# A change to a kernel

A Trainium2 kernel in raw Bass. Each change is traced through the code before it is run; then its result is given, and at the end why.

## The inputs

From the reference program:

~~~python
kernel_name = 'mk_decoder_preln_d4_seqx_r8_9bbc5f'
~~~

The reference program's inputs, by name, type and shape:

~~~text
x: float32 [8, 128, 128]
ctx_2048: float32 [8, 120, 256]
mask_BxS2_if0: int32 [8, 120]
mask_BxS2_ik0: int32 [8, 120]
L0_attn_W_Q: float32 [128, 128]
L0_attn_W_K: float32 [128, 128]
L0_attn_W_V: float32 [128, 128]
L0_attn_W_O: float32 [128, 128]
L0_xattn_W_in: float32 [128, 128]
L0_xattn_b_in: float32 [128]
L0_xattn_g_res: float32 [128]
L0_xattn_g_init: float32 [256]
L0_ffn_gate_w: float32 [128, 8]
L0_ffn_gate_b: float32 [8]
L0_ffn_w1: float32 [8, 128, 512]
L0_ffn_b1: float32 [8, 512]
L0_ffn_w2: float32 [8, 512, 128]
L0_ffn_b2: float32 [8, 128]
L1_attn_ln1_g: float32 [128]
L1_attn_ln1_b: float32 [128]
L1_attn_ln2_g: float32 [128]
L1_attn_ln2_b: float32 [128]
L1_attn_W1: float32 [128, 512]
L1_attn_b1: float32 [512]
L1_attn_W2: float32 [512, 128]
L1_attn_b2: float32 [128]
L1_xattn_b: float32 [1]
L1_ffn_router_w: float32 [8, 128]
L1_ffn_router_b: float32 [8]
L1_ffn_lang_w: float32 [4, 128]
L1_ffn_lang_b: float32 [4]
L1_ffn_w1: float32 [8, 128, 512]
L1_ffn_b1: float32 [8, 512]
L1_ffn_w2: float32 [8, 512, 128]
L1_ffn_b2: float32 [8, 128]
L2_attn_W_in: float32 [128, 512]
L2_attn_conv_w: float32 [4, 256, 256]
L2_attn_conv_b: float32 [256]
L2_attn_W_x: float32 [256, 96]
L2_attn_W_dt: float32 [64, 256]
L2_attn_b_dt: float32 [256]
L2_attn_A_log: float32 [256, 16]
L2_attn_D: float32 [256]
L2_attn_W_out: float32 [256, 128]
L2_xattn_Wq: float32 [128, 1024]
L2_xattn_Wkv: float32 [256, 2048]
L2_xattn_null_kv: float32 [2, 64]
L2_xattn_Wout: float32 [1024, 128]
L2_xattn_ln_scale: float32 [128]
L2_xattn_ln_bias: float32 [128]
L2_ffn_shared_w1: float32 [256, 128]
L2_ffn_shared_w2: float32 [128, 256]
L2_ffn_expert_w1: float32 [8, 256, 128]
L2_ffn_expert_w2: float32 [8, 128, 256]
L2_ffn_router_w: float32 [8, 128]
L2_ffn_ln_gamma: float32 [128]
L2_ffn_ln_beta: float32 [128]
L3_attn_w_qkv: float32 [128, 384]
L3_attn_w_out: float32 [128, 128]
L3_xattn_W_in: float32 [128, 128]
L3_xattn_b_in: float32 [128]
L3_xattn_g_res: float32 [128]
L3_xattn_g_init: float32 [256]
L3_ffn_Wg: float32 [128, 8]
L3_ffn_bg: float32 [8]
L3_ffn_W1: float32 [8, 128, 512]
L3_ffn_b1: float32 [8, 512]
L3_ffn_W2: float32 [8, 512, 128]
L3_ffn_b2: float32 [8, 128]
~~~

## The kernel

This version passes the check below. Parts that the changes do not touch are left out, as marked.

~~~python
from contextlib import ExitStack
import numpy as np
import concourse.bass as bass
from concourse import mybir
F32 = mybir.dt.float32
F32R = mybir.dt.float32r
BF16 = mybir.dt.bfloat16
I32 = mybir.dt.int32
U16 = mybir.dt.uint16
ACT = mybir.ActivationFunctionType
ALU = mybir.AluOpType
AX = mybir.AxisListType
P = 128
B, S, D = 8, 128, 128
TOK = B * S
M, CTX = 120, 256
LN_EPS = 1e-5
HALF = 512
DEPOOL_EPS = 0.001
NEG = -1e30
PT0, OB, MB = 4, 6, 7
Q_SCALE = float(1.0 / np.sqrt(8.0))
def spin(k, pe, bank, n):
    for _ in range(n):
        pe.matmul(k.ps[:, bank, 0:P], k.ident, k.ident, start=True, stop=True)
class Signal:
    def __init__(self, sem):
        self.sem, self.total = sem, 0
    def take(self, count):
        base = self.total
        self.total += count
        return Share(self.sem, base)
class Share:
    def __init__(self, sem, base):
        self.sem, self.base = sem, base
    def upto(self, n):
        return self.sem, n + self.base
class Chain:
    def __init__(self, eng, sem):
        self.eng, self.sem, self.base, self.n = eng, sem, 0, 0
        self.i, self.per = None, 0
    def step(self, ins):
        ins.then_inc(self.sem, 1)
# ... lines 44 to 50 left out
    def link(self, ins):
        self.step(ins)
        self.settle()
# ... lines 54 to 60 left out
def bcast(ap, axis, n):
    new = ap.unsqueeze(axis)
    shape = list(new.shape)
    shape[axis] = n
    return new.to_broadcast(shape)
class Norm:
    def __init__(self, k, src=None, again=False, eps=LN_EPS, own=""):
        self.k, self.src, self.again, self.eps = k, k.x if src is None else src, again, eps
        self.var_ready = k.sig[own + "var_ready"].take(2)
        self.rstd_ready = k.sig[own + "rstd_ready"].take(2)
        self.xn_ready = k.sig[own + "xn_ready"].take(B)
# ... lines 72 to 79 left out
    def normal(self, dve, h):
        k = self.k
        dve.wait_ge(*self.rstd_ready.upto(h + 1))
        for b in range(4 * h, 4 * h + 4):
            dve.tensor_scalar(k.xn[:, b, :], self.src[:, b, :], k.mv[:, b, 0:1], k.rstd[:, b:b + 1],
                              ALU.subtract, ALU.mult).then_inc(self.xn_ready.sem, 1)
# ... lines 86 to 92 left out
    def power(self, pool, h):
        k, q = self.k, slice(4 * h, 4 * h + 4)
        pool.wait_ge(*self.var_ready.upto(h + 1))
        pool.tensor_tensor(k.rstd[:, q], k.var_eps[:, q], bcast(k.minus_half[:, 0], 1, 4), ALU.pow)\
            .then_inc(self.rstd_ready.sem, 1)
    def pool(self, pool):
        for h in range(2):
            self.power(pool, h)
# ... lines 101 to 106 left out
class Turn:
    def __init__(self, k, norm, banks=(PT0, PT0 + 1), scale=1.0, bias=0.0, padded=None, own=""):
        self.k, self.norm, self.banks = k, norm, banks
        self.scale, self.bias, self.padded = scale, bias, padded
        self.turned = k.sig[own + "x_turned"].take(2)
        self.xT_ready = k.sig[own + "xnT_ready"].take(2)
    def tensor_half(self, pe, h, bank=None, n=0):
        k = self.k
        for b in range(4 * h, 4 * h + 4):
            spin(k, pe, bank, n)
            pe.wait_ge(*self.norm.xn_ready.upto(b + 1))
            t = pe.transpose(k.ps[:, self.banks[h], b % 4 * P:(b % 4 + 1) * P], k.xn[:, b, :], k.ident)
        t.then_inc(self.turned.sem, 1)
    def tensor(self, pe):
        for h in range(2):
            self.tensor_half(pe, h)
    def scalar_half(self, act, h):
        k = self.k
        act.wait_ge(*self.turned.upto(h + 1))
        src, dst = k.ps[:, self.banks[h], :], k.xnT[:, h * HALF:(h + 1) * HALF]
        if self.padded is not None:
            src, dst = src.rearrange("p (b t) -> p b t", t=P), self.padded[:, 4 * h:4 * h + 4, 3:3 + P]
        act.activation(dst, src, ACT.Identity, scale=self.scale, bias=self.bias).then_inc(self.xT_ready.sem, 1)
# ... lines 130 to 132 left out
class Attention:
    STEPS = 2 * B
    def __init__(self, k, norm, turn, kind, setup=None, behind=None):
        self.k, self.norm, self.turn, self.kind = k, norm, turn, kind
        self.setup, self.behind = setup, behind
# ... lines 138 to 142 left out
        self.proj = kind in ("rope", "packed")
# ... lines 144 to 146 left out
        sig = k.sig
# ... lines 148 to 170 left out
    def tensor(self, pe, tail=None):
        k = self.k
# ... lines 173 to 180 stand in the diff
            pe.wait_ge(*self.turned_qk.upto(4))
            self.setup.tensor_rows(pe)
        self.scores(pe, 1)
        if self.setup:
            self.setup.tensor_counts(pe)
# ... lines 186 to 191 stand in the diff
            spin(k, pe, PT0, {"self": 2, "context": 3, "packed": 5}[self.kind])
        for s in range(self.STEPS + 4):
# ... lines 194 to 214 left out
    def project(self, pe):
# ... lines 216 to 218 left out
        for h in range(2):
# ... lines 220 to 223 left out
            pe.wait_ge(*self.turn.xT_ready.upto(h + 1))
# ... lines 225 to 237 left out
    def project_half(self, pe, h):
        k = self.k
        at = slice(h * HALF, (h + 1) * HALF)
        pe.wait_ge(*self.turn.xT_ready.upto(h + 1))
        pe.matmul(k.ps[:, MB if h else 2, :], k.l3_qk[0], k.xnT[:, at], start=True, stop=True).then_inc(self.qk_done.sem, 1)
# ... lines 243 to 250 left out
        pe.matmul(k.ps[:, MB if h else 3, :], k.l3_qk[1], k.xnT[:, at], start=True, stop=True).then_inc(self.qk_done.sem, 1)
# ... lines 252 to 283 left out
    def times_v(self, pe, s):
# ... lines 285 to 287 left out
        if i == 0:
# ... lines 289 to 295 left out
            else:
                pe.wait_ge(*self.turn.xT_ready.upto(1))
        if self.dh == 8:
            order = [(j, j // 2, j % 2) for j in (0, 2, 4, 6, 1, 3, 5, 7)]
        else:
            order = [(j, j, 0) for j in range(4)]
        last = 1 if self.dh == 8 else 0
# ... lines 303 to 306 left out
    def back(self, pe, b):
# ... lines 308 to 311 left out
        else:
            pe.wait_ge(*self.turn.xT_ready.upto(2))
# ... lines 314 to 320 left out
    def turn_outputs(self, pe, b):
# ... lines 322 to 325 left out
        pe.transpose(k.ps[:, MB, 2 * P:3 * P], k.o_tok, k.ident).then_inc(self.ot_done.sem, 1)
# ... lines 327 to 331 left out
    def first_parts(self, dve):
        k = self.k
        if self.kind == "packed":
            self.keys_half(dve, 0)
            dve.wait_ge(*self.q_ready.upto(1))
            dve.wait_ge(*self.turned_qk.upto(2))
        else:
            dve.wait_ge(*self.turn.xT_ready.upto(1))
        self.query_key_parts(dve, k.dchain, 0)
        self.key_blocks(dve, 0)
    def vector(self, dve, after, tail=None):
# ... lines 343 to 359 left out
        behind = 0 if self.kind == "packed" else 2
# ... lines 361 to 389 left out
    def keys_half(self, dve, h):
        k = self.k
        dve.wait_ge(*self.qk_done.upto(2 * h + 2))
        dve.tensor_copy(k.k_all[:, h * HALF:(h + 1) * HALF], k.ps[:, MB if h else 3, :]).then_inc(self.turned_qk.sem, 2)
    def keys(self, dve, h):
        k = self.k
        four = lambda v: v.rearrange("p (b t) -> p b t", t=S)
        for j in range(2):
# ... lines 398 to 402 left out
            dve.tensor_tensor(four(k.terms[h][:, r]), four(k.ps[:, 4 * h + 2 * j + 1, :]),
                              bcast(k.sinT, 1, 4), ALU.mult).then_inc(self.turned_qk.sem, 1)
# ... lines 405 to 425 left out
    def turned_weights(self, dve, s):
# ... lines 427 to 431 left out
        dve.tensor_copy(k.pT[s % 2][0:self.T, :, :].rearrange("t h q -> t (h q)")[:, 0:n],
                        k.ps[0:self.T, PT0:PT0 + 2, :].rearrange("t u n -> t (u n)")[:, 0:n]).then_inc(self.pT_ready.sem, 1)
# ... lines 434 to 443 left out
    def residual(self, dve, b):
        k = self.k
        base, dst = (k.xn, k.r) if self.kind == "self" else (k.x, k.x)
        if self.proj:
            dve.wait_ge(*self.y_done.upto(b + 1))
            src = k.ps[:, MB, 3 * P:4 * P]
        else:
            dve.wait_ge(*self.on_ready.upto(b + 1))
            src = k.o_tok
        dve.tensor_tensor(dst[:, b, :], base[:, b, :], src, ALU.add).then_inc(self.res_done.sem, 1)
    def pool(self, pool, after, first, then=None):
        k, c = self.k, self.k.pchain
        if self.kind != "rope":
            pool.wait_ge(*self.turn.xT_ready.upto(1))
        if self.kind == "packed":
            pool.wait_ge(*self.behind.o_done.upto(self.behind.items))
# ... lines 460 to 496 left out
        after.power(pool, 0)
        pool.wait_ge(*self.s_done.upto(self.STEPS))
# ... lines 499 to 505 stand in the diff
        if b >= 2:
            eng.wait_ge(*self.s_done.upto(2 * b - 2))
        if b == 4:
            eng.wait_ge(*self.turn.xT_ready.upto(2))
# ... lines 510 to 564 left out
    def values(self, act, h):
        k = self.k
        bank = OB if self.kind == "packed" else 2 + h
# ... lines 568 to 586 left out
    def outputs(self, act, b):
# ... lines 588 to 591 left out
        act.activation(k.o_aug, k.ps[:, OB, 0:2 * P], ACT.Copy).then_inc(self.o_ready.sem, 1)
    def outputs_turned(self, act, b):
# ... lines 594 to 597 left out
        act.activation(k.oT, k.ps[:, MB, 2 * P:3 * P], ACT.Copy).then_inc(self.oT_ready.sem, 1)
class Experts:
    def __init__(self, k, norm, turn, kind):
        self.k, self.norm, self.turn, self.kind = k, norm, turn, kind
        self.nf = 2 if kind == "bit" else 4
# ... lines 603 to 607 left out
        else:
            first = ["shared", 0, 1] if kind == "bit" else [0, 1]
            split = 3 if kind == "bit" else 6
            self.order = [(e, h) for h in range(2) for e in first] + [(e, h) for e in range(2, split) for h in range(2)] + \
                [(e, h) for h in range(2) for e in range(split, 8)]
        self.items = len(self.order)
        self.last = [max(n for n, it in enumerate(self.order) if it[1] == h) for h in range(2)]
        self.second_at = {"bit": 2, "dense": 0, "gelu": 1, "gate": 1}.get(kind, 0)
# ... lines 616 to 623 stand in the diff
            self.router_done = sig["ff_router_done"].take(1)
        if kind != "bit":
# ... lines 626 to 636 left out
        if kind in ("gelu", "gate", "bit"):
            self.l_ready = sig["ff_l_ready"].take(2 if kind == "gelu" else 1)
            self.e_ready = sig["ff_e_ready"].take(2 if kind == "gelu" else 1)
    def index(self, e, h):
        return self.order.index((e, h))
    def last_of(self, e):
        return max(self.index(e, h) for h in range(2))
    def sync(self, sp, w1, w2, before=()):
        for other in before:
            sp.wait_ge(*other.o_done.upto(other.items))
        if self.kind == "dense":
            self.load_w1(sp, w1, 1)
            self.load_w2(sp, w2, 1)
            return
        for e in range(2):
            self.load_w1(sp, w1[e], e)
            self.load_w2(sp, w2[e], e)
        for e in range(2, 8):
            sp.wait_ge(*self.w1_split[e % 2].upto(e // 2))
            self.load_w1(sp, w1[e], e)
            sp.wait_ge(*self.o_done.upto(self.last_of(e - 2) + 1))
            self.load_w2(sp, w2[e], e)
    def load_w1(self, sp, w1, e):
        sp.dma_start(self.k.w1[e % 2][:, :], w1).then_inc(self.w1_loaded[e % 2].sem, 16)
    def load_w2(self, sp, w2, e):
        sp.dma_start(self.k.w2[e % 2][:, :, :], w2.rearrange("(c p) d -> p c d", p=P)).then_inc(self.w2_loaded[e % 2].sem, 16)
    def tensor(self, pe, tail=None, beside=None):
        k = self.k
        self.layer1(pe, 0)
        if beside is not None:
            beside(pe, -1)
        for n in range(self.items):
            if n == self.second_at:
                self.turn.tensor_half(pe, 1)
                if self.routed:
                    self.route_logits(pe)
            if self.kind == "dense":
                self.layer2(pe, n)
            if n + 1 < self.items:
                self.layer1(pe, n + 1)
            elif tail is not None:
                tail(pe)
            if beside is not None:
                beside(pe, n)
            if self.kind != "dense":
                self.layer2(pe, n)
            if self.b2 and n == 2:
                self.turn_weights(pe)
            if self.b2 and n == 3:
                self.biases(pe)
    def route_logits(self, pe):
        k = self.k
        R = {"gelu": 12}.get(self.kind, 8)
        for t in range(B):
            pe.wait_ge(*self.turn.xT_ready.upto(t // 4 + 1))
# ... lines 692 to 694 left out
    def turn_weights(self, pe):
        k = self.k
        pe.wait_ge(*self.w_ready.upto(1))
        pe.transpose(k.ps[0:64, 7, 0:P], k.w[:, :], k.ident).then_inc(self.w_turned.sem, 1)
# ... lines 699 to 706 left out
    def layer1(self, pe, n):
        k = self.k
        e, h = self.order[n]
        pe.wait_ge(*self.x_split.upto(h + 1))
# ... lines 711 to 718 left out
        for c in range(self.nf):
            if n:
                pe.wait_ge(*self.h_ready.upto(self.nf * (n - 1) + c + 1))
            for j, (w, x) in enumerate(parts):
                m = pe.matmul(k.ps[:, c, :], w[:, c * P:(c + 1) * P], x[:, h * HALF:(h + 1) * HALF],
                              start=j == 0, stop=j == len(parts) - 1)
            m.then_inc(self.h_done.sem, 1)
    def layer2(self, pe, n):
        k = self.k
        e, h = self.order[n]
        if self.kind == "bit" and n == 3:
# ... lines 730 to 735 stand in the diff
            w2 = [k.bit_w2T[:, at + c * P:at + (c + 1) * P] for c in range(2)]
        else:
            w2 = [k.w2[e % 2][:, c, :] for c in range(4)]
            pe.wait_ge(*self.w2_loaded[e % 2].upto(16 * (e // 2 + 1)))
# ... lines 740 to 747 stand in the diff
            if n == self.second_at + 1:
                self.turn.scalar_half(act, 1)
# ... lines 750 to 761 left out
            if self.b2 and n == 3:
                act.wait_ge(*self.w_turned.upto(1))
                act.activation(k.wT_small, k.ps[0:64, 7, 0:P], ACT.Copy).then_inc(self.wT_ready.sem, 1)
# ... lines 765 to 768 left out
    def hidden(self, act, n):
        k = self.k
        e, h = self.order[n]
        if n >= 2:
            act.wait_ge(*self.o_done.upto(n - 1))
        for c in range(self.nf):
            act.wait_ge(*self.h_done.upto(self.nf * n + c + 1))
# ... lines 776 to 793 left out
    def split_x(self, dve, h):
        dve.wait_ge(*self.turn.xT_ready.upto(h + 1))
        self.split(dve, self.k.dchain, self.k.xnT, self.x_high, self.x_low, h * HALF).then_inc(self.x_split.sem, 1)
    def vector(self, dve, after=None, done=None):
# ... lines 798 to 801 left out
        for n in range(self.items):
            if n or self.kind != "bit":
                self.add(dve, n, k.x)
            if n in splits:
                e = splits[n]
                dve.wait_ge(*self.h_done.upto(self.nf * (self.last_of(e - 2) + 1)))
                self.split_w1(dve, c, e)
            if self.b2 and n == 3:
                dve.wait_ge(*self.b2_done.upto(1))
                dve.wait_ge(*self.acc_done.upto(4))
# ... lines 812 to 814 left out
            if after is not None and n in self.last:
                h = self.last.index(n)
                dve.wait_ge(*self.acc_done.upto(n + 1))
# ... lines 818 to 827 left out
    def first_weights(self, pool):
        for e in (0, 1) if self.routed else (1,):
            self.split_w1(pool, self.k.pchain, e)
# ... lines 831 to 834 left out
    def add(self, dve, n, acc):
        k = self.k
        e, h = self.order[n]
# ... lines 838 to 852 stand in the diff
        dve.wait_ge(*self.router_done.upto(1))
        G = k.ps[:, 6, 0:16 * B].rearrange("s (t r) -> s t r", r=16)
# ... lines 855 to 858 left out
        c.link(dve.tensor_tensor(L, G[:, :, 0:8], bcast(k.router_b[self.kind], 1, B), ALU.add))
        if self.kind == "gate":
# ... lines 861 to 864 left out
            dve.tensor_tensor(W, W, L, ALU.mult).then_inc(self.w_ready.sem, 1)
            dve.wait_ge(*self.w_ready.upto(1))
            return
        if self.kind == "gelu":
# ... lines 869 to 871 left out
            dve.tensor_tensor(G4, G4, bcast(k.peak[:, :], 2, 4), ALU.subtract).then_inc(self.l_ready.sem, 1)
# ... lines 873 to 888 left out
        last = dve.tensor_reduce(k.rank[:, :, :], k.more[:, :, :, :], AX.X, ALU.add)
# ... lines 890 to 894 left out
        last.then_inc(self.l_ready.sem, 1)
# ... lines 896 to 902 left out
        if self.kind == "gelu":
            dve.tensor_tensor(W, L, bcast(k.peak[:, :], 2, 8), ALU.mult).then_inc(self.w_ready.sem, 1)
# ... lines 905 to 907 left out
class Depool:
    def __init__(self, k, norm, turn, w_inT, setup=None):
        self.k, self.norm, self.turn, self.w_inT, self.setup = k, norm, turn, w_inT, setup
        self.banks = (2, 3) if setup else (1, PT0 + 1)
        self.y_done = k.sig["dp_y_done"].take(2)
# ... lines 913 to 922 left out
    def tensor_half(self, pe, h):
        k = self.k
        pe.wait_ge(*self.turn.xT_ready.upto(h + 1))
        for b in range(4 * h, 4 * h + 4):
            m = pe.matmul(k.ps[:, self.banks[h], b % 4 * P:(b % 4 + 1) * P], k.xnT[:, b * P:(b + 1) * P], self.w_inT,
                          start=False, stop=True, skip_group_check=True)
        m.then_inc(self.y_done.sem, 1)
# ... lines 930 to 934 left out
class AfterNorm:
    def __init__(self, k, gain, bias, eps=LN_EPS):
        self.k, self.gain, self.bias, self.eps = k, gain, bias, eps
        self.var_ready = k.sig["other_var_ready"].take(2)
        self.rstd_ready = k.sig["other_rstd_ready"].take(2)
        self.bias_in = k.sig["an_bias_in"].take(1)
    def pool_bias(self, pool):
        k = self.k
        pool.tensor_tensor(k.x[:, :, :], k.x[:, :, :], bcast(self.bias, 1, B), ALU.add).then_inc(self.bias_in.sem, 1)
    def power(self, pool, h):
        k, q = self.k, slice(4 * h, 4 * h + 4)
        pool.wait_ge(*self.var_ready.upto(h + 1))
        pool.tensor_tensor(k.rstd[:, q], k.var_eps[:, q], bcast(k.minus_half[:, 0], 1, 4), ALU.pow)\
            .then_inc(self.rstd_ready.sem, 1)
# ... lines 949 to 952 left out
    def centre(self, dve, h):
        k = self.k
        for b in range(4 * h, 4 * h + 4):
            k.dchain.step(dve.scalar_tensor_tensor(k.xn[:, b, :], k.r[:, b, :], k.mv[:, b, 0:1], self.gain,
                                                   ALU.subtract, ALU.mult))
    def add(self, dve, h, after):
# ... lines 959 to 962 left out
        for b in range(4 * h, 4 * h + 4):
            c.step(dve.scalar_tensor_tensor(k.x[:, b, :], k.xn[:, b, :], k.rstd[:, b:b + 1], k.x[:, b, :], ALU.mult, ALU.add))
# ... lines 965 to 980 stand in the diff
        self.k, self.norm, self.turn = k, norm, turn
        sig = k.sig
        t = lambda name, n: sig["mb_" + name].take(n)
        self.win_turned = t("win_turned", 1)
        self.winT_ready = t("winT_ready", 1)
        self.taps_done = t("taps_done", 2)
        self.taps_ready = t("taps_ready", 2)
# ... lines 988 to 1016 left out
    def tensor(self, pe, beside):
# ... lines 1018 to 1020 left out
        pe.wait_ge(*self.taps_ready.upto(2))
        pe.wait_ge(*self.turn.xT_ready.upto(1))
        self.gate_inputs(pe, 0)
        self.convolve(pe, 0, 0)
        pe.wait_ge(*self.turn.xT_ready.upto(2))
# ... lines 1026 to 1049 left out
        for b in range(B):
# ... lines 1051 to 1054 left out
                              k.mb_wout[:, c, :], start=c == 0, stop=c == 1)
            if b % 4 == 3:
# ... lines 1057 to 1083 stand in the diff
        for tap in range(self.K):
            m = pe.matmul(k.ps[:, 2 * o + h, :], k.mb_taps[:, tap, o * P:(o + 1) * P],
                          k.xpad[:, 4 * h:4 * h + 4, tap:tap + P], start=tap == 0, stop=tap == self.K - 1)
        m.then_inc(self.conv_done.sem, 1)
    def gate_inputs(self, pe, h):
        k = self.k
        for c in range(2):
            pe.matmul(k.ps[:, 6 - 2 * c + h, :], k.mb_win[:, (2 + c) * P:(3 + c) * P],
# ... lines 1092 to 1118 left out
        at = self.N + s % self.N
# ... lines 1120 to 1165 left out
    def sums_out(self, act):
# ... lines 1167 to 1169 left out
        act.activation(k.yg[:, 0, :], k.ps[:, 4:6, :].rearrange("p a n -> p (a n)"), ACT.Copy).then_inc(self.y_read.sem, 1)
        act.wait_ge(*self.last_summed.upto(1))
        act.activation(k.s_last[:, 0, :], k.s_last[:, 0, :], ACT.Copy, scale=k.cols[:, j:j + 1]).then_inc(self.y_read.sem, 1)
# ... lines 1173 to 1182 left out
    def gates(self, act, h):
        k = self.k
        for c in range(2):
            act.wait_ge(*self.in_done.upto(2 * h + c + 1))
            act.activation(k.gate[:, c, h * HALF:(h + 1) * HALF], k.ps[:, 6 - 2 * c + h, :], ACT.Silu)                .then_inc(self.gate_ready.sem, 1)
# ... lines 1188 to 1194 left out
    def narrow_in(self, act, h):
        k = self.k
        at = slice(h * HALF, (h + 1) * HALF)
        act.wait_ge(*self.dl_done.upto(h + 1))
        act.activation(k.dlT[:, at], k.ps[0:64, 4 + h, :], ACT.Copy).then_inc(self.dl_ready.sem, 1)
        act.activation(k.bc[:, at], k.ps[64:128, 4 + h, :], ACT.Copy).then_inc(self.bc_rounded.sem, 1)
# ... lines 1201 to 1204 left out
    def spread_in(self, act, s):
# ... lines 1206 to 1209 left out
        act.activation(k.cb[s % 2], k.ps[:, 2:4, :].rearrange("p a n -> p (a n)"), ACT.Copy).then_inc(self.c_ready.sem, 1)
    def last_of(self, c):
        return self.k.s[c][:, :].rearrange("p (b t) -> p b t", t=S)[:, :, S - 1]
    def vector(self, dve, after):
# ... lines 1214 to 1224 left out
        for s in range(self.steps):
# ... lines 1226 to 1236 left out
            dve.tensor_tensor_scan(k.s[s % 2], k.dA[s % 2].rearrange("p b t -> p (b t)"), k.dbu,
                                   0.0, ALU.mult, ALU.add).then_inc(self.scanned.sem, 1)
# ... lines 1239 to 1250 left out
        at = slice(h * HALF, (h + 1) * HALF)
# ... lines 1252 to 1254 left out
    def driven(self, dve, c, h):
        k, at = self.k, slice(h * HALF, (h + 1) * HALF)
        dve.wait_ge(*self.delta_ready.upto(2 * h + c + 1))
        dve.tensor_tensor(k.du[:, c, at], k.delta[:, c, at], k.u[:, c, at], ALU.mult).then_inc(self.du_ready.sem, 1)
# ... lines 1259 to 1278 left out
    def pool(self, pool):
# ... lines 1280 to 1284 left out
        pool.tensor_tensor(k.fold, k.ident[:, 64:96], k.ident[:, 96:128], ALU.add).then_inc(self.fill_ready.sem, 1)
        for s in range(self.steps):
# ... lines 1287 to 1294 left out
            if s < self.steps - 1:
                pool.tensor_tensor(k.sC[s % 2], k.s[s % 2], k.cb[s % 2], ALU.mult).then_inc(self.sc_ready.sem, 1)
# ... lines 1297 to 1300 left out
            if s == self.N + 6:
                pool.wait_ge(*self.gate_ready.upto(4))
                k.pchain.settle()
                pool.tensor_tensor(k.yg[:, 0, :], k.yg[:, 0, :], k.gate[:, 0, :], ALU.mult).then_inc(self.yg_ready.sem, 1)
class WideCross:
# ... lines 1306 to 1309 left out
    def __init__(self, k, norm, turn):
        self.k, self.norm, self.turn = k, norm, turn
        sig = k.sig
        n = self.STEPS
        self.clear = sig["wc_clear"].take(1)
        self.q_done = sig["wc_q_done"].take(n)
        self.k_done = sig["wc_k_done"].take(n)
        self.v_done = sig["wc_v_done"].take(n)
        self.q_ready = sig["wc_q_ready"].take(n)
        self.k_ready = sig["wc_k_ready"].take(n)
        self.v_ready = sig["wc_v_ready"].take(n)
        self.s_done = sig["wc_s_done"].take(n)
        self.max_ready = sig["wc_max_ready"].take(n)
        self.p_ready = sig["wc_p_ready"].take(n)
        self.rec_ready = sig["wc_rec_ready"].take(n)
        self.pn_ready = sig["wc_pn_ready"].take(n)
        self.pt_done = sig["wc_pt_done"].take(n)
        self.pT_ready = sig["wc_pT_ready"].take(n)
        self.av_done = sig["wc_av_done"].take(n)
        self.o_ready = sig["wc_o_ready"].take(n)
        self.y_done = sig["wc_y_done"].take(B)
        self.y_ready = sig["wc_y_ready"].take(B)
    def sync(self, sp, null_v):
        k = self.k
        sp.wait_ge(*self.turn.xT_ready.upto(2))
        sp.dma_start(k.wv[M:M + 1, :].rearrange("o (h d) -> o h d", h=self.H), bcast(null_v, 1, self.H))\
            .then_inc(k.loads["null_v"], 16)
    def pool(self, pool, norm, after):
        k = self.k
        pool.wait_ge(*self.turn.xT_ready.upto(2))
        k.arrived(pool, "null_k")
        pool.tensor_copy(k.kT[:, :, M], k.null_k[:, 0:1].to_broadcast([P, 8])).then_inc(self.clear.sem, 1)
        norm.pool_bias(pool)
        for s in range(self.STEPS):
            pool.wait_ge(*self.rec_ready.upto(s + 1))
            w = k.pair[s % 2][:, :, 0:self.T]
            pool.tensor_tensor(w, w, bcast(k.rec[s % 2][:, 0:8], 2, self.T), ALU.mult).then_inc(self.pn_ready.sem, 1)
            if s == 12:
                norm.power(pool, 0)
            if s == 13:
                after.power(pool, 0)
# ... lines 1351 to 1601 left out
class Setup:
    def __init__(self, k):
# ... lines 1604 to 1630 left out
        self.keyrow = t("keyrow", 1)
# ... lines 1632 to 1654 left out
    def scalar_index(self, act):
        k = self.k
        act.wait_ge(*self.idx_turned.upto(1))
        act.activation(k.idxT[0:M, :], k.ps[0:M, 7, 0:B], ACT.Copy).then_inc(self.idxT_ready.sem, 1)
# ... lines 1659 to 1687 left out
    def tensor_rows(self, pe):
        k = self.k
        k.arrived(pe, "rows")
        pe.transpose(k.ps[:, 6, 0:NROWS], k.rows[0:NROWS, :], k.ident[0:NROWS, 0:NROWS]).then_inc(self.small_turned.sem, 1)
        k.arrived(pe, "routers")
        pe.transpose(k.ps[:, 6, P:P + 20], k.router_rows[0:20, :], k.ident[0:20, 0:20]).then_inc(self.small_turned.sem, 1)
    def scalar_rows(self, act):
        k = self.k
        act.wait_ge(*self.small_turned.upto(2))
        act.activation(k.cols[:, :], k.ps[:, 6, 0:NROWS], ACT.Copy).then_inc(self.small_ready.sem, 1)
        act.activation(k.routerT[:, :], k.ps[:, 6, P:P + 20], ACT.Copy).then_inc(self.small_ready.sem, 1)
# ... lines 1699 to 1733 left out
    def pool_counts(self, pool):
# ... lines 1735 to 1738 left out
        pool.tensor_tensor(k.ctx_n[0:M, :, :], k.ctx[0:M, :].rearrange("p (b c) -> p b c", c=CTX)[:, :, 0:D],
                           bcast(k.ctx_ms[0:M, :], 2, D), ALU.mult).then_inc(self.ctxn_ready.sem, 1)
# ... lines 1741 to 1830 left out
    def vector_mask_parts(self, dve):
# ... lines 1832 to 1838 left out
        dve.tensor_copy(k.key16[64:96, :], row[64:96, :]).then_inc(self.keyrow.sem, 1)
class BitWeights:
    def __init__(self, k):
        self.k = k
        t = lambda name, n: k.sig["bw_" + name].take(n)
        self.scale_ready = t("scale_ready", 1)
        self.rounded = t("rounded", 1)
        self.turned = t("turned", 9)
        self.in_sbuf = t("in_sbuf", 9)
    def vector(self, dve):
# ... lines 1849 to 1855 left out
        dve.tensor_scalar(k.bit_mhalf[:, :], k.bit_scale[:, :], -0.5, None, ALU.mult).then_inc(self.scale_ready.sem, 1)
    def pool(self, pool):
        k, c = self.k, self.k.pchain
        pool.wait_ge(*self.scale_ready.upto(1))
        for j, (raw, n, width) in enumerate(((k.bit_raw1, 18, P), (k.bit_raw2, 9, 2 * P))):
            for t in range(n):
                q = slice(18 * j + t, 18 * j + t + 1)
                scale, times = (k.bit_scale[:, q], ALU.mult) if j else (1.0, ALU.mult)
                c.step(pool.tensor_scalar(k.bit_up[:, 0:width], raw[:, t, :], k.bit_half[:, q], scale, ALU.is_gt, times))
                c.link(pool.tensor_scalar(k.bit_down[:, 0:width], raw[:, t, :], k.bit_mhalf[:, q], scale, ALU.is_lt, times))
                last = pool.tensor_tensor(raw[:, t, :], k.bit_up[:, 0:width], k.bit_down[:, 0:width], ALU.subtract)
                if j == 1 and t == n - 1:
                    last.then_inc(self.rounded.sem, 1)
                else:
                    c.link(last)
    def tensor(self, pe):
        k = self.k
        pe.wait_ge(*self.rounded.upto(1))
        for e in range(9):
            if e >= 2:
                pe.wait_ge(*self.in_sbuf.upto(e - 1))
            for c in range(2):
                pe.transpose(k.ps[:, e % 2, c * P:(c + 1) * P], k.bit_raw1[:, 2 * e + c, :], k.ident)
            for c in range(2):
                t = pe.transpose(k.ps[:, e % 2, (2 + c) * P:(3 + c) * P], k.bit_raw2[:, e, c * P:(c + 1) * P], k.ident)
            t.then_inc(self.turned.sem, 1)
# ... lines 1882 to 1888 left out
class Arena:
    def __init__(self, tensor):
        self.tensor, self.at, self.most = tensor, 0, 0
    def take(self, *shape, dtype=F32):
        n = int(np.prod(shape))
        words = n if dtype == F32 else (n + 1) // 2
        v = self.tensor[:, self.at:self.at + words]
        if dtype == BF16:
            v = v.bitcast(BF16)
        self.at += (words + 7) // 8 * 8
        self.most = max(self.most, self.at)
        assert self.at <= self.tensor.shape[1], (self.at, self.tensor.shape)
        if len(shape) == 2:
            v = v.rearrange("p (a b) -> p a b", a=shape[0])
        elif len(shape) == 3:
            v = v.rearrange("p (a b c) -> p a b c", a=shape[0], b=shape[1])
        return v
    def rewind(self, at):
        self.at = at
class Kit:
    def arrived(self, eng, group):
        eng.wait_ge(self.loads[group], 16 * LOADS[group])
SIGNALS = """at_vb_ready at_vp_done at_qk_done at_turned_qk at_q_ready wc_clear var_ready rstd_ready
xn_ready x_turned xnT_ready at_kv_ready at_v_ready
# ... lines 1913 to 1919 stand in the diff
wc_s_done wc_max_ready wc_p_ready wc_rec_ready wc_pn_ready wc_pt_done wc_pT_ready wc_y_done wc_y_ready
wc_q_done wc_k_done wc_k_ready wc_av_done wc_o_ready wc_v_done wc_q_ready wc_v_ready su_w_turned
# ... lines 1922 to 1929 left out
def decoder(nc, a, out):
    ctx = ExitStack()
    with ctx:
        k = Kit()
        k.sig = {n: Signal(ctx.enter_context(nc.semaphore(n))) for n in SIGNALS}
# ... lines 1935 to 1938 left out
        stored = ctx.enter_context(nc.semaphore("stored"))
# ... lines 1940 to 1943 left out
        k.ps = ctx.enter_context(nc.psum_tensor("banks", [P, 8, HALF], F32))
        early = keep.take(3 * P + 6)
        k.ident, k.cosT, k.sinT = (early[:, j * P:(j + 1) * P] for j in range(3))
# ... lines 1947 to 1951 left out
        k.x, k.xn, k.r = (keep.take(B, D) for _ in range(3))
        k.xnT = keep.take(TOK)
# ... lines 1954 to 1964 left out
        k.ln1_g, k.ln1_b, k.dense_b2 = k.wide["ln1_g"], k.wide["ln1_b"], k.wide["dense_b2"]
# ... lines 1966 to 1978 left out
        k.mb_win, k.mb_conv, k.mb_wx, k.wx_all = keep.take(4 * P), keep.take(8, 2 * P), keep.take(2, 96), keep.take(2, P)
# ... lines 1980 to 1984 left out
        k.w2 = [keep.take(4, D) for _ in range(2)]
        k.bit_scale, k.bit_half, k.bit_mhalf = (keep.take(27) for _ in range(3))
        at = keep.at
# ... lines 1988 to 2005 left out
        at = work.at
# ... lines 2007 to 2030 left out
        k.hT = [work.take(4, HALF) for _ in range(2)]
# ... lines 2032 to 2038 left out
        k.gate, k.u = work.take(2, TOK), work.take(2, TOK)
        k.delta, k.du, k_sC = work.take(2, TOK), work.take(2, TOK), work.take(2, TOK)
        at = work.at
# ... lines 2042 to 2052 left out
        k.mb_taps = k.mb_conv.rearrange("p n o -> p (n o)")[:, 0:4 * 2 * P].rearrange("p (n o) -> p n o", n=4)
        k.mb_winT = k.p[0][:, 0:2, :]
# ... lines 2055 to 2057 left out
        setup = Setup(k)
# ... lines 2059 to 2068 left out
        n3 = Norm(k)
        t3 = Turn(k, n3, (OB, MB))
# ... lines 2071 to 2077 stand in the diff
        t6 = Turn(k, n6, (OB, MB), scale=1.0 / np.sqrt(16.0))
        l1_cross = Attention(k, n6, t6, "context")
        n7 = Norm(k)
        t7 = Turn(k, n7, (0, PT0 + 1))
        l1_ffn = Experts(k, n7, t7, "gelu")
# ... lines 2083 to 2088 stand in the diff
        l2_after = AfterNorm(k, k.wide["ln_scale"], k.wide["ln_bias"], eps=1e-6)
        n11 = Norm(k, again=True)
# ... lines 2091 to 2093 left out
        t12 = Turn(k, n12, (OB, MB))
        l3_attn = Attention(k, n12, t12, "packed", behind=l2_ffn)
        n13 = Norm(k, again=True)
        t13 = Turn(k, n13, (0, PT0), scale=col("g_res3"))
        l3_cross = Depool(k, n13, t13, k.wT[:, 5, :])
        n14 = Norm(k, own="other_")
        t14 = Turn(k, n14, (0, MB), own="other_")
        l3_ffn = Experts(k, n14, t14, "gate")
        block = ctx.enter_context(nc.Block())
        @block.sync
        def _(sp):
            issued = dict.fromkeys(LOADS, 0)
            def load(group, dst, src):
                sp.dma_start(dst, src).then_inc(k.loads[group], 16)
# ... lines 2108 to 2143 left out
            sp.wait_ge(preset, PRESETS)
# ... lines 2145 to 2166 left out
            l0_ffn.sync(sp, a["L0_ffn_w1"], a["L0_ffn_w2"])
            l1_dense.sync(sp, a["L1_attn_W1"], a["L1_attn_W2"], before=(l0_ffn,))
            l1_ffn.sync(sp, a["L1_ffn_w1"], a["L1_ffn_w2"], before=(l1_dense,))
            sp.wait_ge(*bits.in_sbuf.upto(9))
            load("wide_cross", k.wq, a["L2_xattn_Wq"])
            load("wide_cross", k.wkv, a["L2_xattn_Wkv"].rearrange("(e p) f -> p e f", p=P))
            load("wide_cross", k.wout, a["L2_xattn_Wout"].rearrange("(c p) d -> p c d", p=P))
# ... lines 2174 to 2184 stand in the diff
                setup.tensor_spread(pe, 0)
            if j == 1:
# ... lines 2187 to 2242 left out
        def _(pe):
# ... lines 2244 to 2252 left out
            k.arrived(pe, "gates")
            spin(k, pe, OB, 10)
# ... lines 2255 to 2266 stand in the diff
            bits.tensor(pe)
            t8.tensor_half(pe, 1)
            pe.wait_ge(*bits.in_sbuf.upto(9))
            l2_mamba.tensor(pe, l2_cross)
# ... lines 2271 to 2277 left out
            l3_ffn.tensor(pe, beside=depool_second)
        def beside_relu(dve, n):
# ... lines 2280 to 2282 left out
                setup.vector_mask_parts(dve)
            if n == 14:
# ... lines 2285 to 2300 stand in the diff
            k.dchain = Chain(dve, chains[0])
            dve.wait_ge(preset, PRESETS)
# ... lines 2303 to 2306 left out
            n0.normal(dve, 0)
# ... lines 2308 to 2352 left out
        def _(act):
# ... lines 2354 to 2362 left out
            setup.scalar_context(act, 1)
            t2.scalar_half(act, 0)
# ... lines 2365 to 2373 stand in the diff
            bits.scalar(act)
            t8.scalar_half(act, 1)
            l2_mamba.scalar(act)
# ... lines 2377 to 2384 left out
        def _(pool):
# ... lines 2386 to 2391 left out
            l0_attn.pool(pool, n1, l0_ffn)
            n2.pool(pool)
# ... lines 2394 to 2404 stand in the diff
            l1_cross.pool(pool, n7, l1_ffn)
            n8.pool(pool)
            l2_mamba.pool(pool)
            n9.pool(pool)
            l2_cross.pool(pool, l2_after, n11)
# ... lines 2410 to 2416 stand in the diff
    from concourse.bass_utils import run_bass_kernel_spmd as _run
    arrays = {f"in_{name}_dram": np.ascontiguousarray(v) for name, v in inputs.items()}
# ... lines 2419 to 2421 left out
    for name, v in arrays.items():
# ... lines 2423 to 2426 left out
~~~

## The check

Each version is built for the chip and then run in the instruction-level simulator with its race detector on. The run must end, and the outputs must be finite and agree with the reference within bounds. A version can fail by a data race, a semaphore race, a deadlock, NaN or inf, wrong values, a read of memory that it has not written, or a refusal by the build. The simulator fills memory that was never written with NaN and refuses most reads of bytes that still belong to an earlier tile.

## Change 1, to the kernel above

~~~diff
--- before.py
+++ after.py
@@ -173,8 +173,8 @@
         if self.kind == "rope":
             self.project(pe)
             k.arrived(pe, "masks")
-        if not self.proj:
-            spin(k, pe, MB, {"self": 1, "context": 10}[self.kind])
+        if self.kind == "self":
+            spin(k, pe, MB, 1)
         self.scores(pe, 0)
         if self.setup:
             self.project_v(pe)
@@ -186,6 +186,8 @@
             spin(k, pe, PT0, 4)
         if self.kind == "packed":
             pe.wait_ge(*self.behind.acc_done.upto(self.behind.items))
+        if self.kind == "context":
+            pe.wait_ge(*self.behind.taps_ready.upto(2))
         if self.kind != "rope":
             spin(k, pe, PT0, 3)
             self.turn.tensor_half(pe, 1, PT0, 2)
@@ -499,7 +501,7 @@
         pool.wait_ge(*after.xn_ready.upto(4))
         first.first_weights(pool)
         if then is not None:
-            then.power(pool, 0)
+            then(pool)
         after.power(pool, 1)
     def query_key_parts(self, eng, c, b):
         k, p = self.k, b % 2
@@ -616,8 +618,9 @@
         sig = k.sig
         self.h_done = sig["ff_h_done"].take(self.items * self.nf)
         self.h_ready = sig["ff_h_ready"].take(self.items * self.nf)
-        self.o_done = sig["ff_o_done"].take(self.items)
-        self.acc_done = sig["ff_acc_done"].take(self.items)
+        self.singles = 4 if kind == "gate" else 1
+        self.o_done = sig["ff_o_done"].take(self.items + self.singles - 1)
+        self.acc_done = sig["ff_acc_done"].take(self.items + self.singles - 1)
         self.x_split = sig["ff_x_split"].take(2)
         self.x_high, self.x_low = k.bit_x_parts if kind == "bit" else k.x_parts
         if self.routed:
@@ -730,6 +733,11 @@
             spin(k, pe, 7, 10)
         if n >= 2:
             pe.wait_ge(*self.acc_done.upto(n - 1))
+        if self.kind == "dense":
+            pe.wait_ge(*self.turn.xT_ready.upto(h + 1))
+            for j in range(4):
+                at = h * HALF + j * P
+                pe.matmul(k.ps[:, 4 + n % 2, j * P:(j + 1) * P], k.xnT[:, at:at + P], k.ident, start=True, stop=True)
         pe.wait_ge(*self.h_ready.upto(self.nf * (n + 1)))
         if self.kind == "bit":
             at = 0 if e == "shared" else (e + 1) * 256
@@ -740,8 +748,10 @@
         for j in range(4):
             for c in range(self.nf):
                 m = pe.matmul(k.ps[:, 4 + n % 2, j * P:(j + 1) * P], k.hT[n % 2][:, c, j * P:(j + 1) * P], w2[c],
-                              start=c == 0, stop=c == self.nf - 1)
-        m.then_inc(self.o_done.sem, 1)
+                              start=c == 0 and self.kind != "dense", stop=c == self.nf - 1,
+                              skip_group_check=self.kind == "dense")
+            if j == 3 or n == self.items - 1 and self.singles == 4:
+                m.then_inc(self.o_done.sem, 1)
     def scalar(self, act, rates=None, beside=None):
         k = self.k
         for n in range(self.items):
@@ -838,15 +848,23 @@
         dve.wait_ge(*self.o_done.upto(n + 1))
         if n:
             dve.wait_ge(*self.acc_done.upto(n))
-        if e == "shared" or self.kind == "dense":
+        if self.kind == "dense":
+            ins = dve.tensor_tensor(acc[:, 4 * h:4 * h + 4, :], bcast(k.dense_b2, 1, 4),
+                                    k.ps[:, 4 + n % 2, :].rearrange("s (b d) -> s b d", d=D), ALU.add)
+        elif e == "shared":
             ins = dve.tensor_tensor(acc[:, 4 * h:4 * h + 4, :], acc[:, 4 * h:4 * h + 4, :],
                                     k.ps[:, 4 + n % 2, :].rearrange("s (b d) -> s b d", d=D), ALU.add)
         else:
             for j in range(4):
                 t = 4 * h + j
+                single = n == self.items - 1 and self.singles == 4
+                if single:
+                    dve.wait_ge(*self.o_done.upto(n + 1 + j))
                 ins = dve.scalar_tensor_tensor(acc[:, t, :], k.ps[:, 4 + n % 2, j * P:(j + 1) * P],
                                                k.w[:, 8 * t + e:8 * t + e + 1], acc[:, t, :],
                                                ALU.mult, ALU.add)
+                if single and j < 3:
+                    ins.then_inc(self.acc_done.sem, 1)
         ins.then_inc(self.acc_done.sem, 1)
     def route(self, dve):
         k, c = self.k, self.k.dchain
@@ -965,16 +983,6 @@
         c.settle()
         token_stats(k, dve, k.x, range(4 * h, 4 * h + 4))
         after.variance(dve, h)
-class DenseStart:
-    def __init__(self, k, norm):
-        self.k, self.norm = k, norm
-        self.ready = k.sig["dense_start"].take(2)
-    def pool_half(self, pool, h):
-        k, q = self.k, slice(4 * h, 4 * h + 4)
-        pool.wait_ge(*self.norm.xn_ready.upto(4 * h + 4))
-        k.pchain.link(pool.tensor_tensor(k.r[:, q, :], k.xn[:, q, :], bcast(k.ln1_g, 1, 4), ALU.mult))
-        k.pchain.link(pool.tensor_tensor(k.r[:, q, :], k.r[:, q, :], bcast(k.ln1_b, 1, 4), ALU.add))
-        pool.tensor_tensor(k.r[:, q, :], k.r[:, q, :], bcast(k.dense_b2, 1, 4), ALU.add).then_inc(self.ready.sem, 1)
 class Mamba:
     N, K, C = 16, 4, 2
     def __init__(self, k, norm, turn):
@@ -1057,27 +1065,30 @@
                 m.then_inc(self.out_done.sem, 1)
         beside.first_keys(pe, 0)
         beside.first_keys(pe, 1)
-    def tensor_taps(self, pe):
+    def tensor_win(self, pe):
         k = self.k
         k.arrived(pe, "mamba")
         for c in range(2):
-            t = pe.transpose(k.ps[:, 6, c * P:(c + 1) * P], k.mb_win[:, c * P:(c + 1) * P], k.ident)
+            t = pe.transpose(k.ps[:, PT0 + 1, c * P:(c + 1) * P], k.mb_win[:, c * P:(c + 1) * P], k.ident)
         t.then_inc(self.win_turned.sem, 1)
-        pe.wait_ge(*self.winT_ready.upto(1))
+    def tensor_taps(self, pe):
+        k = self.k
         for j in range(2):
             for c in range(2):
-                m = pe.matmul(k.ps[:, 6 + j, :].rearrange("p (a o) -> p a o", a=2), k.mb_winT[:, c, :],
+                m = pe.matmul(k.ps[:, (MB, PT0)[j], :].rearrange("p (a o) -> p a o", a=2), k.mb_winT[:, c, :],
                               k.mb_conv[:, 4 * j:4 * j + 4, :].rearrange("p (a c) o -> p c a o", c=2)[:, c],
                               start=c == 0, stop=c == 1)
             m.then_inc(self.taps_done.sem, 1)
+    def scalar_win(self, act):
+        k = self.k
+        act.wait_ge(*self.win_turned.upto(1))
+        act.activation(k.mb_winT, k.ps[:, PT0 + 1, 0:2 * P].rearrange("p (c d) -> p c d", c=2), ACT.Copy)\
+            .then_inc(self.winT_ready.sem, 1)
     def scalar_taps(self, act):
         k = self.k
-        act.wait_ge(*self.win_turned.upto(1))
-        act.activation(k.mb_winT, k.ps[:, 6, 0:2 * P].rearrange("p (c d) -> p c d", c=2), ACT.Copy)\
-            .then_inc(self.winT_ready.sem, 1)
         act.wait_ge(*self.taps_done.upto(2))
         for j in range(2):
-            act.activation(k.mb_taps[:, 2 * j:2 * j + 2, :], k.ps[:, 6 + j, :].rearrange("p (a o) -> p a o", a=2), ACT.Copy)\
+            act.activation(k.mb_taps[:, 2 * j:2 * j + 2, :], k.ps[:, (MB, PT0)[j], :].rearrange("p (a o) -> p a o", a=2), ACT.Copy)\
                 .then_inc(self.taps_ready.sem, 1)
     def convolve(self, pe, h, o):
         k = self.k
@@ -1913,7 +1924,7 @@
 at_clear sa_s_done sa_max_ready sa_p_ready sa_pt_done sa_pT_ready sa_av_done sa_o_ready
 sa_back_done sa_on_ready sa_res_done sa_ot_done sa_y_done at_oT_ready ff_h_done ff_h_ready ff_o_done ff_acc_done
 ff_router_done ff_w_ready ff_w_turned ff_wT_ready ff_b2_done ff_l_ready ff_e_ready ff_x_split ff_w1_split0
-ff_w1_split1 dp_y_done other_var_ready other_rstd_ready an_bias_in dense_start mb_in_done mb_fill_ready mb_win_turned mb_winT_ready mb_taps_done mb_taps_ready mb_gate_ready mb_conv_done mb_u_ready
+ff_w1_split1 dp_y_done other_var_ready other_rstd_ready an_bias_in mb_in_done mb_fill_ready mb_win_turned mb_winT_ready mb_taps_done mb_taps_ready mb_gate_ready mb_conv_done mb_u_ready
 mb_dl_done mb_dl_ready mb_bc_ready mb_bc_rounded mb_dt_done mb_delta_ready mb_du_ready
 mb_a_exp mb_started mb_pad_ready mb_b_done mb_c_done mb_c_ready mb_dA_ready mb_dbu_done
 mb_scanned mb_sc_ready mb_y_done mb_lasts_ready mb_last_summed mb_y_read mb_yg_ready mb_out_done
@@ -2071,7 +2082,6 @@
         l1_attn = Attention(k, n3, t3, "self")
         n4 = Norm(k, src=k.r)
         t4 = Turn(k, n4, (0, PT0 + 1), scale=col("ln1_g"), bias=col("ln1_b"))
-        l1_start = DenseStart(k, n4)
         l1_dense = Experts(k, n4, t4, "dense")
         l1_after = AfterNorm(k, k.wide["ln2_g"], k.wide["ln2_b"])
         n6 = Norm(k)
@@ -2083,6 +2093,7 @@
         n8 = Norm(k)
         t8 = Turn(k, n8, (OB, MB), padded=k.xpad)
         l2_mamba = Mamba(k, n8, t8)
+        l1_cross.behind = l2_mamba
         n9 = Norm(k)
         t9 = Turn(k, n9)
         l2_cross = WideCross(k, n9, t9)
@@ -2174,11 +2185,12 @@
             l2_cross.sync(sp, a["L2_xattn_null_kv"][1:2])
             issued["null_v"] += 1
             l3_ffn.sync(sp, a["L3_ffn_W1"], a["L3_ffn_W2"], before=(l1_ffn,))
-            for h in range(2):
-                sp.wait_ge(*l3_ffn.acc_done.upto(l3_ffn.last[h] + 1))
-                sp.dma_start(out[4 * h:4 * h + 4].rearrange("b s d -> s b d"), k.x[:, 4 * h:4 * h + 4, :])\
-                    .then_inc(stored, 16)
-            sp.wait_ge(stored, 32)
+            sp.wait_ge(*l3_ffn.acc_done.upto(l3_ffn.last[0] + 1))
+            sp.dma_start(out[0:4].rearrange("b s d -> s b d"), k.x[:, 0:4, :]).then_inc(stored, 16)
+            for b in range(4, B):
+                sp.wait_ge(*l3_ffn.acc_done.upto(l3_ffn.last[1] + b - 3))
+                sp.dma_start(out[b], k.x[:, b, :]).then_inc(stored, 16)
+            sp.wait_ge(stored, 80)
             assert issued == LOADS, (issued, LOADS)
         def pooled_first(pe, j):
             if j == 0:
@@ -2255,12 +2267,11 @@
             l0_ffn.tensor(pe, tail=lambda pe: t3.tensor_half(pe, 0))
             l1_attn.tensor(pe, tail=lambda pe, j: t4.tensor_half(pe, 0) if j == -1 else None)
             spin(k, pe, 1, 2)
-            l1_dense.tensor(pe)
+            l2_mamba.tensor_win(pe)
+            l1_dense.tensor(pe, beside=lambda pe, n: pe.wait_ge(*l2_mamba.winT_ready.upto(1)) if n < 0 else None)
+            pe.wait_ge(*setup.keyrow.upto(1))
+            t6.tensor_half(pe, 0)
             l2_mamba.tensor_taps(pe)
-            pe.wait_ge(*setup.keyrow.upto(1))
-            pe.wait_ge(*l2_mamba.taps_ready.upto(2))
-            spin(k, pe, MB, 12)
-            t6.tensor_half(pe, 0)
             l1_cross.tensor(pe, tail=lambda pe, j: t7.tensor_half(pe, 0) if j == -1 else None)
             spin(k, pe, 1, 3)
             l1_ffn.tensor(pe, tail=lambda pe: t8.tensor_half(pe, 0))
@@ -2285,16 +2296,15 @@
                 l1_attn.first_parts(dve)
         def dense_sums(dve):
             for h in range(2):
-                dve.wait_ge(*l1_start.ready.upto(h + 1))
+                if h:
+                    n6.normal(dve, 0)
                 l1_dense.add(dve, h, k.r)
                 dve.wait_ge(*l1_dense.acc_done.upto(h + 1))
                 token_stats(k, dve, k.r, range(4 * h, 4 * h + 4))
                 l1_after.variance(dve, h)
                 if h:
-                    n6.normal(dve, 0)
+                    l1_cross.first_parts(dve)
                 l1_after.centre(dve, h)
-                if h:
-                    l1_cross.first_parts(dve)
                 l1_after.add(dve, h, n6)
         @block.vector
         def _(dve):
@@ -2365,9 +2375,10 @@
             l0_ffn.scalar(act)
             t3.scalar_half(act, 0)
             l1_attn.scalar(act, tail=lambda act, j: t4.scalar_half(act, 0) if j < 0 else None)
+            l2_mamba.scalar_win(act)
             l1_dense.scalar(act)
+            t6.scalar_half(act, 0)
             l2_mamba.scalar_taps(act)
-            t6.scalar_half(act, 0)
             l1_cross.scalar(act, tail=lambda act, j: t7.scalar_half(act, 0) if j < 0 else None)
             l1_ffn.scalar(act, l2_mamba.scalar_rates)
             t8.scalar_half(act, 0)
@@ -2394,11 +2405,7 @@
             bits.pool(pool)
             setup.pool_pooled(pool)
             n3.power(pool, 0)
-            l1_attn.pool(pool, n4, l1_dense)
-            pool.wait_ge(*l1_dense.x_split.upto(2))
-            for h in range(2):
-                l1_start.pool_half(pool, h)
-            l1_after.pool_bias(pool)
+            l1_attn.pool(pool, n4, l1_dense, l1_after.pool_bias)
             l1_after.power(pool, 0)
             n6.power(pool, 0)
             l1_after.power(pool, 1)
@@ -2410,7 +2417,7 @@
             l2_after.power(pool, 1)
             n11.power(pool, 1)
             n12.power(pool, 0)
-            l3_attn.pool(pool, n13, l3_ffn, n14)
+            l3_attn.pool(pool, n13, l3_ffn, lambda pool: n14.power(pool, 0))
             n14.power(pool, 1)
 def kernel(**inputs):
     import concourse.bacc as _bacc
~~~

### Trace

**Step 1. Hunks in order.**
- `Attention.tensor`: the MB spin is kept only for "self". "context" gains `pe.wait_ge(*self.behind.taps_ready.upto(2))` before the PT0 spin.
- `Attention.pool`: `then.power(pool, 0)` becomes `then(pool)`.
- `Experts.__init__`: `singles` is 4 for gate, else 1; the `o_done` and `acc_done` shares grow by 3 for gate.
- `layer2`: for dense, four matmuls of `k.xnT` by `k.ident` go into bank `4 + n % 2`, then the w2 matmuls run with `start=False`. The last gate item increments `o_done` per j.
- `add`: dense takes `bcast(k.dense_b2)` plus PSUM. The last gate item waits and increments per j.
- `DenseStart` and its signal go.
- Mamba taps are split into `tensor_win`/`scalar_win` (bank 5) and `tensor_taps`/`scalar_taps` (banks 7, 4).
- `l1_cross.behind = l2_mamba` is set.
- SP: one store of half 0, four stores of half 1, `stored` 80.
- PE, DVE, ACT and Pool orders around `l1_dense` change.

**Step 2. Signals and removed names.** All `l1_start` uses go with the class: the DVE wait, the Pool loop, the constructor and the semaphore name. The callers of `pool` with a fourth argument are `l1_attn` (the bound `pool_bias`) and `l3_attn` (a lambda); both are callable. `taps_ready`, `win_turned` and `winT_ready` existed before with the same totals of 2, 1 and 1.

**Step 3. Early bias on Pool.** Could `pool_bias` write `k.x` while n3 still reads it? Pool has passed `s_done.upto(self.STEPS)` of l1_attn and `after.xn_ready.upto(4)`, where after is n4. All 16 score steps include batches 4 to 7, and their operands need `xT_ready.upto(2)`, hence all of n3's normal. The "self" residual has base `k.xn` and dst `k.r`, so it leaves `k.x` alone. `l1_after.add` reads `k.x` later; its bias wait lies in left-out lines. No conflict shows.

**Step 4. Window transpose.** `tensor_win` writes bank 5 after l1_attn. ACT runs `scalar_win` before `l1_dense.scalar`. PE issues layer1(0), then `beside(pe, -1)` waits `winT_ready.upto(1)`, and only then does n = 0 = `second_at` let `tensor_half(pe, 1)` write bank 5. ACT needs only `win_turned`, already issued, so no cycle forms. `k.mb_winT` is `k.p[0]`; it is now live across l1_dense, and whether that overlaps the expert buffers depends on left-out arena lines.

**Step 5. Banks for the taps.** Is bank 4 free when taps j=1 write it? Its last reader is `l1_dense.add(0)`. PE first runs `t6.tensor_half(pe, 0)`, waiting n6's `xn_ready` 1 to 4. DVE issues `n6.normal(dve, 0)` at h=1, after add(0) and the `acc_done.upto(1)` wait, so that read is finished. Bank 7 takes j=0. The next writer of bank 7 is t6's second half, behind `taps_ready.upto(2)`, and the same wait protects the PT0 spin. ACT does t6 half 0, then the taps, the same order as PE.

**Step 6. DVE order.** `n6.normal(0)` needs `n6.power(0)`, which Pool issues before `l1_after.power(1)`. It writes `k.xn[:, 0:4]`, while `centre(1)` writes 4 to 7. `first_parts` waits t6's `xT_ready.upto(1)`; PE reaches that transpose without needing `centre(1)`. No deadlock follows.

**Step 7. Dense bank order.** For n=0 PE waits `xT_ready.upto(1)` and writes bank 4. For n=1 it waits `xT_ready.upto(2)`, so `scalar_half(act, 1)` has finished reading bank 5. `k.xnT` holds ln1_g times xn plus ln1_b, from t4's `scale=col("ln1_g"), bias=col("ln1_b")`. Multiplying a [D, 128 tokens] stationary block by the identity gives [tokens, D], the very value DenseStart used to form apart from `dense_b2`, which the new add supplies. The operands and shapes are legal, and the algebra needs the w2 matmuls to accumulate on top.

**Step 8. Do they accumulate?** The identity matmuls carry `start=True` on each of four column blocks of one 2 KiB bank:
- j=0 clears the bank's bits and sets columns 0 to 127.
- j=1 clears the whole bank again and sets only 128 to 255.
- j=2 clears it and sets 256 to 383.
- j=3 clears it and leaves only 384 to 511 set.

The Trainium skill's PSUM page says that a first-marked matmul clears the bits over the entire bank for the quadrants written, without clearing data, and that a later unmarked matmul overwrites where the bit is clear. Each output here covers 128 partitions, so all quadrants are affected.

The second loop now has `start=c == 0 and self.kind != "dense"`, False for every c. At j=0, c=0 the bits of columns 0 to 127 are clear: hT@w2[0] replaces the residual, then c=1,2,3 add. j=1 and j=2 do the same. Only j=3 finds set bits and keeps its residual. `skip_group_check=True` disables a check, not this rule.

So batches 0, 1, 2 and 4, 5, 6 get `k.r` = `dense_b2` plus the MLP output, without the order-one normalised residual. The add no longer reads the old `k.r`, so nothing restores it. The values are finite: every column was written.

**Step 9. Did the old loop have this trouble?** There each j finished c=0 to 3 before the next `start=True`, so cleared bits of a finished group did no harm. The new loop opens four groups first, which is the difference.

**Step 10. Gate tail counts.** Gate has 16 items, last item n=15 with h=1, and `last` = [13, 15]. PE increments `o_done` to 16, 17, 18, 19; DVE waits 16+j. `acc_done` reaches 16 to 19. SP waits 14, then 15+b-3 = 16..19 for b=4..7. Five stores give 80. The counts agree.

**Step 11. Bank sharing in that tail.** After `o_done` 16, DVE reads bank 5 columns 0 to 127 while PE writes columns 128 onward of the same bank; no wait separates them. The skill's PSUM page calls this a collision even at disjoint columns. The bytes are disjoint, so whether the detector reports it is not shown here. It remains a possible bank conflict late in the kernel.

**Step 12. Weighing.** The lost residual in the dense layer happens on every schedule and follows directly from the written-bits. It passes through l1_after's norm into `k.x` and on to the outputs. The gate-tail bank sharing ranks second, since it depends on the detector's granularity. No deadlock or build refusal was found. The forecast is finite but wrong outputs.

Verdict before the run: it gives wrong values (chance of passing: 7 in 100).

### Result

The version failed with a data race.

~~~text
PsumBankConflict: PSUM bank conflict (core 0): DVE READ(banks) and the earlier PE WRITE(banks) both use PSUM bank 5, partitions 0-31, and nothing orders them: the earlier instruction is PE instruction #4419 and engine DVE is only synchronized with PE instructions through #4407.
Prior Instruction I-6156 :  PE Matmult out=[dt.float32@banks_set+2944:[[4096, 128], [1, 128]]] in=[dt.float32@keep_set+24952:[[33488, 128], [1, 128]], dt.float32@work_set+13232:[[14848, 128], [1, 128]]] start_tensor_calc=False stop_tensor_calc=True tile_size=(128, 128) tile_position=(0, 0)  update:S[ff_o_done]++1
Current Instruction I-8591 : DVE TensorScalarPtr wait:S[ff_o_done]>=68 out=[dt.float32@keep_set+1160:[[33488, 128], [1, 128]]] in=[dt.float32@banks_set+2560:[[4096, 128], [1, 128]], dt.float32@keep_set+22863:[[33488, 128], [1, 1]], dt.float32@keep_set+1160:[[33488, 128], [1, 128]]] op0=AluOpType.mult reverse0=False op1=AluOpType.add reverse1=False apply_transpose=False is_tensor_scalar_addr=False is_scalar_tensor_tensor=True is_tensor_tensor_scan=False negate_second_output=False  update:S[ff_acc_done]++1
~~~

## Trying a fix

Step 11 found this race: offset 2560 is column 0 of bank 5 and 2944 its column 384, read by DVE at `ff_o_done` 68 (52 + 16) while PE's last group writes. Step 8's cleared bits also need mending: each residual must be accumulated before the next start. Banks 0 to 3 are free after `h_ready`.

~~~diff
--- before.py
+++ after.py
@@ -736,7 +736,4 @@
         if self.kind == "dense":
             pe.wait_ge(*self.turn.xT_ready.upto(h + 1))
-            for j in range(4):
-                at = h * HALF + j * P
-                pe.matmul(k.ps[:, 4 + n % 2, j * P:(j + 1) * P], k.xnT[:, at:at + P], k.ident, start=True, stop=True)
         pe.wait_ge(*self.h_ready.upto(self.nf * (n + 1)))
         if self.kind == "bit":
@@ -746,7 +743,12 @@
             w2 = [k.w2[e % 2][:, c, :] for c in range(4)]
             pe.wait_ge(*self.w2_loaded[e % 2].upto(16 * (e // 2 + 1)))
+        single = n == self.items - 1 and self.singles == 4
         for j in range(4):
+            dst = k.ps[:, j if single else 4 + n % 2, j * P:(j + 1) * P]
+            if self.kind == "dense":
+                x0 = h * HALF + j * P
+                pe.matmul(dst, k.xnT[:, x0:x0 + P], k.ident, start=True, stop=True)
             for c in range(self.nf):
-                m = pe.matmul(k.ps[:, 4 + n % 2, j * P:(j + 1) * P], k.hT[n % 2][:, c, j * P:(j + 1) * P], w2[c],
+                m = pe.matmul(dst, k.hT[n % 2][:, c, j * P:(j + 1) * P], w2[c],
                               start=c == 0 and self.kind != "dense", stop=c == self.nf - 1,
                               skip_group_check=self.kind == "dense")
@@ -861,5 +863,5 @@
                 if single:
                     dve.wait_ge(*self.o_done.upto(n + 1 + j))
-                ins = dve.scalar_tensor_tensor(acc[:, t, :], k.ps[:, 4 + n % 2, j * P:(j + 1) * P],
+                ins = dve.scalar_tensor_tensor(acc[:, t, :], k.ps[:, j if single else 4 + n % 2, j * P:(j + 1) * P],
                                                k.w[:, 8 * t + e:8 * t + e + 1], acc[:, t, :],
                                                ALU.mult, ALU.add)
~~~

In the last gate item, DVE reads bank j only after that bank's group has ended, while PE moves to another bank. The `h_ready` wait shows that the hidden outputs in banks 0 to 3 were read. Each dense block completes before another start clears bits. Counts stay the same. The risk is a left-out user of banks 0 to 3 beside the gate tail, or a value error hidden by the race; both look small. Chance of passing: 84 in 100.

The patched version passed the check.

The run confirms that the patched version meets no race, keeps its counts and gives values within bounds; it was not run on a chip. The bank change cures the reported conflict and keeps the stepwise handover. Moving the dense residual matmuls behind the `h_ready` wait gives up their chance to run before it. No run tested that hunk alone, so the need for it is not proven by a run. That no left-out line uses banks 0 to 3 beside the tail was a guess.

## Why change 1 failed

The deciding rule is bank-wide: the Trainium skill's PSUM page keys collisions on bank × quadrant, even at disjoint columns. Before the change `o_done` rose only after block j=3, so DVE read a finished bank. By the same page a chip is harmed as well: where a PE write and a DVE read meet in one bank and quadrant at the same time, `PSUM_COLLISION` is raised and the read can come back wrong (not run).

The trace in hindsight. Step 11 found this pair but left it as "whether the detector reports it is not shown here". The check lists a data race as a failure, and the PSUM page that step 11 itself cites keys the hazard on the bank, so disjoint bytes were no ground to rank the pair second. With no wait holding back blocks 1 to 3, nothing in the code kept the two apart.

Step 12 then took the certainty of the value fault as deciding. Wrong finite values show when outputs are compared after the run, while a race stops the run earlier. Even a certain value fault in an earlier layer therefore loses to a race in the last one.

The other fault, traced in step 8, stands by the PSUM page's written-bits rule, though no run showed it, as the race came first. The patched version does not have it, because each block's residual now comes directly before its own w2 matmuls. The counts in step 10 are right.

To carry over. When one completion increment per PSUM bank is split into one per column block, check whether PE can still write that bank, in the same quadrants, while another engine reads the finished block. In ranking faults, put an unordered bank access ahead of wrong values, which are seen only at the final comparison.
